# A change to a kernel

A Trainium2 kernel in raw Bass. Each change is traced through the code before it is run; then its result is given, and at the end why.

## The inputs

From the reference program:

~~~python
kernel_name = 'mk_adaln_attn_ffn_d1_seqx_r2_8c72aa'
~~~

The reference program's inputs, by name, type and shape:

~~~text
x: float32 [2, 2048, 512]
cond_1024: float32 [2, 512]
L0_cond_conv_b: float32 [512]
L0_cond_Wp: float32 [512, 128]
L0_cond_bp: float32 [128]
L0_cond_Ws: float32 [512, 64]
L0_cond_bs: float32 [64]
L0_cond_A_log: float32 [64]
L0_cond_dt_log: float32 [64]
L0_cond_Wo: float32 [64, 512]
L0_cond_bo: float32 [512]
L0_attn_ln_g: float32 [512]
L0_attn_ln_b: float32 [512]
L0_attn_W_in: float32 [512, 2048]
L0_attn_conv_w: float32 [1024, 1, 4]
L0_attn_conv_b: float32 [1024]
L0_attn_W_b: float32 [1024, 16]
L0_attn_W_c: float32 [1024, 16]
L0_attn_W_delta: float32 [1024, 1024]
L0_attn_b_delta: float32 [1024]
L0_attn_log_A: float32 [1024, 16]
L0_attn_Dp: float32 [1024]
L0_attn_W_out: float32 [1024, 512]
L0_cond2_base_layer: float32 [512, 512]
L0_cond2_w1: float32 [512, 512]
L0_cond2_b1: float32 [512]
L0_cond2_w2: float32 [512, 8192]
L0_cond2_b2: float32 [8192]
L0_cond2_ln_g: float32 [512]
L0_cond2_ln_b: float32 [512]
L0_ffn_w1: float32 [2048, 512]
L0_ffn_b1: float32 [2048]
L0_ffn_w2: float32 [512, 2048]
L0_ffn_b2: float32 [512]
~~~

## The kernel

This version passes the check below. Parts that the changes do not touch are left out, as marked.

~~~python
from contextlib import ExitStack
import concourse.bass as bass
from concourse import mybir
ALU = mybir.AluOpType
ACT = mybir.ActivationFunctionType
F32 = mybir.dt.float32
BF16 = mybir.dt.bfloat16
AX = mybir.AxisListType
P = 128
B, L, D = 2, 2048, 512
T = 256
NBLK = B * L // T
NT = T // P
KD = D // P
N0 = 64
DI = 1024
ND = DI // P
NS = 16
G = 4
# ... lines 20 to 25 stand in the diff
NY = N0 + 2
EPS = 1e-5
MAGIC = 12582912.0
CAP = 2.0 ** 40
# ... lines 30 to 38 left out
def jobs_of(k, bank):
    return [j for j in BANK if BANK[j] == bank and (k >= 1 or j not in BACK) and (0 <= k < NBLK or j not in TURN)
            and (k < NBLK - 1 or j in BACK + TURN)]
def jobs_before(job, k):
    bank = BANK[job]
    if isinstance(k, int):
        return sum(len(jobs_of(i, bank)) for i in range(-1, k)) + jobs_of(k, bank).index(job)
    mine = jobs_of(1, bank)
    first = len(jobs_of(-1, bank)) + len(jobs_of(0, bank))
    return len(mine) * k + (first - len(mine) + mine.index(job))
def wait(eng, sem, value):
    if isinstance(value, int) and value <= 0:
        return
    eng.wait_ge(sem, value)
def scan_phase(nc, V, big, s_big, vec, xT_in, w_p, w_s, w_o, w_in, w_bc, w_delta, w_out, f_w1, f_w2, c2_w1, c2_w2,
               lr_dram, x2_dram):
    ctx = ExitStack()
    with ctx:
        def sb(name, shape, dt=F32):
            return ctx.enter_context(nc.sbuf_tensor(name, shape, dt))
        def pb(name, shape, dt=F32):
            return ctx.enter_context(nc.psum_tensor(name, shape, dt))
# ... lines 61 to 66 stand in the diff
        Win = big[0][:, :].rearrange("p (k c) -> p k c", k=KD)
        Wbc = sb("Wbc", [P, ND, 2 * NS])
        Wd = big[1][:, :].rearrange("p (k c) -> p k c", k=ND)
        Wout = sb("Wout", [P, ND, D])
        nA = sb("nA", [P, ND, NS])
        ident = sb("ident", [P, P])
        half = sb("half", [P, NT + G])
# ... lines 74 to 84 left out
        zs = sb("zs", [P, 2, NT, DI])
        ln_full = sb("lnbuf", [P, 2 * 2 * T])
        lnbuf = ln_full[:, :].rearrange("p (s t) -> p s t", s=2)
        Mx = big[0][:, 0:4 * DI].rearrange("p (k c) -> p k c", k=4)
        Mz = big[0][:, 4 * DI:5 * DI]
        y0k = big[0][:, 6 * DI:6 * DI + 2 * T].rearrange("p (b t) -> p b t", b=2)
        y0r = sb("y0r", [P, NT, NY])
        y0s = sb("y0s", [P, 2, T + 3])
        xb = sb("xb", [P, 2, ND, T])
        delta = sb("delta", [P, 2, ND, T])
        bcs = st0[0:2 * NS, :]
        Bbc = sb("Bbc", [P, NS, T])
        Cbc = sb("Cbc", [P, NS, T])
# ... lines 98 to 103 stand in the diff
        chunk = [v.rearrange("p (k c) -> p k c", k=KD) for v in (
            delta[:, 0, :, :].rearrange("p a b -> p (a b)"), zs[:, 0, :, :].rearrange("p a b -> p (a b)"),
            xb[:, 0, :, :].rearrange("p a b -> p (a b)"))]
        wfree = Wtap[:, :, :, :].rearrange("p a b c -> p (a b c)")
# ... lines 108 to 114 left out
        MTk = ring[:, 1:RING, :, :].rearrange("p a b c -> p (a b c)")[:, 0:ND * 4 * NY]\
            .rearrange("p (m k n) -> p m k n", m=ND, k=4)
        cond = V[:, V_COND:V_COND + 2 * KD].rearrange("p (d b) -> p d b", b=2)
        NCH = 2 * RANK
        a_ps = [pb(f"a_ps{i}", [P, G, T]) for i in range(2)]
        work = [pb(f"work{i}", [P, 512]) for i in range(2)]
        yT_ps = pb("yT_ps", [P, NT, P])
        abank = [a_ps[i // 2][:, 2 * (i % 2):2 * (i % 2) + 2, :].rearrange("p a b -> p (a b)") for i in range(4)]
        u_full = pb("u_ps", [P, 512])
        u_ps = u_full[:, 0:T]
# ... lines 125 to 147 left out
        s_mxt = sem("s_mxt")
        s_mxs = sem("s_mxs")
        s_mxp = sem("s_mxp")
        s_mxc = sem("s_mxc")
# ... lines 152 to 157 stand in the diff
        s_dmin = sem("s_dmin")
        s_dln = sem("s_dln")
        s_delta = sem("s_delta")
        s_u = sem("s_u")
        s_bx = sem("s_bx")
        s_a = sem("s_a")
        s_scan = sem("s_scan")
        s_hc = sem("s_hc")
        s_tr = sem("s_tr")
# ... lines 167 to 182 left out
        def run_steps(eng, step):
            step(-1, 1, True, False, False)
            step(0, 0, True, False, True)
            with eng.Fori(0, (NBLK - 2) // 2) as i:
                step(2 * i + 1, 1, True, True, True)
                step(2 * i + 2, 0, True, True, True)
            step(NBLK - 1, 1, False, True, True)
            step(NBLK, 0, False, True, False)
        def delta_ready(eng, k, dt):
            eng.wait_ge(s_delta, 4 * k + dt // 2 + 1)
# ... lines 193 to 196 left out
        def _(sp):
# ... lines 198 to 203 left out
            sp.dma_start(big[0][:, :], w_in).then_inc(s_w[3], 16)
            sp.dma_start(Wbc[:, :, :], w_bc).then_inc(s_w[4], 16)
            sp.dma_start(big[1][:, :], w_delta).then_inc(s_w[5], 16)
            sp.dma_start(Wout[:, :, :], w_out).then_inc(s_w[6], 16)
            def step(k, par, front, back, scan):
                n = k + 1
                last = isinstance(k, int) and k == NBLK - 1
                if front and not (isinstance(k, int) and k == NBLK - 2):
# ... lines 212 to 214 left out
                if last:
                    sp.wait_ge(s_scan, NQ * k)
                    sp.dma_start(chunk[0], c2_w1).then_inc(s_cw1, 16)
                    sp.wait_ge(s_gate, ND * k)
                    sp.dma_start(chunk[1], c2_w2[0]).then_inc(s_chunk[0], 16)
                if back:
                    for tt in range(NT):
                        sp.wait_ge(free[BANK[f"WOUT{tt}"]], jobs_before(f"WOUT{tt}", k) + 1)
                        sp.dma_start(x2_dram[bass.ds(k - 1, 1), tt].rearrange("a p d -> (a p) d"),
                                     x2row[:, :]).then_inc(s_st[tt], 16)
                if last:
                    sp.wait_ge(full[BANK["WOUT1"]], jobs_before("WOUT1", k) + 1)
                    for i, w in enumerate((f_w1, f_w2)):
                        sp.dma_start(big[i][:, :], w).then_inc(s_big[i], 16)
                    def keep_row(c):
                        sp.wait_ge(s_rowcp, c + 1)
                        sp.dma_start(lr_dram[c], xw[:, c % 2, :]).then_inc(s_rowst[c % 2], 16)
                    for c in range(1, NCH):
                        if c == 1:
                            sp.wait_ge(full[BANK["WOUT1"]], jobs_before("WOUT1", k) + 1)
                        if c == 2:
                            sp.wait_ge(s_h, 1)
                        if c >= 3:
                            sp.wait_ge(s_row, c - 2)
                            keep_row(c - 3)
                        sp.dma_start(chunk[(c + 1) % 3], c2_w2[c]).then_inc(s_chunk[c % 3], 16)
                    for c in range(NCH - 3, NCH):
                        keep_row(c)
                    for i in range(2):
                        sp.wait_ge(s_rowst[i], 16 * NCH // 2)
# ... lines 245 to 252 stand in the diff
                        sp.dma_start(Bbc[:, G * g:G * g + G, :],
                                     bc_dram[bpar:bpar + 1, G * g:G * g + G, :].to_broadcast([P, G, T]))\
                            .then_inc(s_bl[g], 16)
                    def cload(g):
                        if scan:
                            sp.wait_ge(s_hc, NQ * n - NG + g + 1)
                        sp.dma_start(Cbc[:, G * g:G * g + G, :],
                                     bc_dram[bpar:bpar + 1, NS + G * g:NS + G * g + G, :].to_broadcast([P, G, T]))\
# ... lines 261 to 264 left out
            with sp.Fori(0, (NBLK - 4) // 2) as i:
                step(2 * i + 1, 1, True, True, True)
                step(2 * i + 2, 0, True, True, True)
            step(NBLK - 3, 1, True, True, True)
            step(NBLK - 2, 0, True, True, True)
            step(NBLK - 1, 1, False, True, True)
            step(NBLK, 0, False, True, False)
            sp.wait_ge(s_st[0], 16 * NBLK)
            sp.wait_ge(s_st[1], 16 * NBLK + 16)
        @block.gpsimd
        def _(pool):
            nc.gpsimd.memset(ident[:, :], 1.0).then_inc(s_zero, 1)
            nc.gpsimd.memset(half[:, 0:NT], -0.5).then_inc(s_zero, 1)
            nc.gpsimd.memset(half[:, NT:NT + G], 1.0).then_inc(s_zero, 1)
# ... lines 279 to 281 left out
            nc.gpsimd.memset(carry[:, :, :, :], 0.0).then_inc(s_zero, 1)
# ... lines 283 to 288 left out
            pool.wait_ge(s_zero, 10)
            nc.gpsimd.affine_select(out=ident[:, :], in_=ident[:, :], compare_op=ALU.is_equal, fill=0.0,
                                    base=0, pattern=[[-1, P]], channel_multiplier=1).then_inc(s_ident, 1)
            ident1 = half[:, NT:NT + G].rearrange("p (g o) -> p g o", o=1)
# ... lines 293 to 303 stand in the diff
                            nc.gpsimd.memset(ones, 1.0).then_inc(s_ones, 1)
                        if q == 5:
                            pool.wait_ge(s_cln, 4)
                            for b in range(2):
                                r = nc.gpsimd.tensor_tensor(cs[:, 1, b:b + 1], cs[:, 1, b:b + 1], half[:, 0:1],
                                                            ALU.pow)
                            r.then_inc(s_cpow, 1)
                    if not scan:
                        continue
                    if g == 0:
                        wait(pool, s_xb, 2 * k + (2 if dt >= ND // 2 else 1))
                        wait(pool, s_tr, NQ * k + NG * (dt - 2) + 1)
                        nc.gpsimd.tensor_tensor(xdp[:, dt % 2, :], xb[:, par, dt, :],
                                                V[:, V_DP + dt:V_DP + dt + 1].to_broadcast([P, T]), ALU.mult)\
                            .then_inc(s_xdp, 1)
                    pool.wait_ge(s_scan, NQ * k + q + 1)
                    h = ring[:, q % RING, :, :]
                    nc.gpsimd.tensor_tensor(carry[:, par, dt, G * g:G * g + G].rearrange("p (g o) -> p g o", o=1),
                                            h[:, :, T - 1:T], ident1, ALU.mult).then_inc(s_carry, 1)
# ... lines 323 to 325 left out
                    nc.gpsimd.tensor_tensor(h, h, Cbc[:, G * g:G * g + G, :], ALU.mult).then_inc(s_hc, 1)
            run_steps(pool, step)
        @block.scalar
        def _(act):
            act.wait_ge(s_vec, 16)
            nc.scalar.activation(sc0[0:N0, 0:2], V[0:N0, V_ALOG:V_ALOG + 2], ACT.Exp).then_inc(s_setA, 1)
            act.wait_ge(s_setD, 1)
            nc.scalar.activation(sc0[0:N0, 0:2], sc0[0:N0, 0:2], ACT.Ln, bias=1.0).then_inc(s_setA, 1)
            nc.scalar.activation(nA[:, :, :].rearrange("p a b -> p (a b)"), V[:, V_LOGA:V_LOGA + ND * NS], ACT.Exp)\
                .then_inc(s_setA, 1)
            def step(k, par, front, back, scan):
                n, fp = k + 1, 1 - par
# ... lines 338 to 340 left out
                def prj():
                    ps = take("PRJ")
                    if isinstance(k, int) and k == -1:
                        act.wait_ge(s_setD, 8)
                    nc.scalar.activation(e0[:, :], ps[0:N0, 0:T], ACT.Exp, bias=sc0[0:N0, 4:5]).then_inc(s_e0, 1)
                    wait(act, s_c0, 6 * n)
# ... lines 347 to 375 left out
                def mx_copy():
                    for m in range(ND):
                        act.wait_ge(s_mxp, m + 1)
                        nc.scalar.activation(Mx[0:NY, :, P * m:P * m + P],
                                             abank[2 + m % 2][0:NY, :].rearrange("p (k c) -> p k c", k=4), ACT.Copy)\
                            .then_inc(s_mxc, 1)
                def zcopy(j):
                    ps = take(f"Z{j}")
                    if j == 0:
                        wait(act, s_gate, ND * k)
                    nc.scalar.activation(zs[:, fp, j // 2, 512 * (j % 2):512 * (j % 2) + 512], ps[:, :], ACT.Copy)\
                        .then_inc(free[BANK[f"Z{j}"]], 1)
                def xcopy(j):
                    ps = take(f"XB{j}")
                    for m in range(2):
                        mt = 2 * j + m
                        r = nc.scalar.activation(xb[:, fp, mt, :], ps[:, T * m:T * m + T], ACT.Identity,
                                                 bias=V[:, V_CB + mt:V_CB + mt + 1])
                    r.then_inc(free[BANK[f"XB{j}"]], 1)
                def silu():
                    for j in (ND // 2 - 2, ND // 2 - 1):
                        act.wait_ge(free[BANK[f"XB{j}"]], jobs_before(f"XB{j}", k) + 1)
                    for i in range(2):
                        v = xb[:, fp, 4 * i:4 * i + 4, :].rearrange("p a b -> p (a b)")
                        nc.scalar.activation(v, v, ACT.Silu).then_inc(s_xb, 1)
                def zsilu():
                    for j in range(NT * DI // 512):
                        act.wait_ge(free[BANK[f"Z{j}"]], jobs_before(f"Z{j}", k) + 1)
                    for tt in range(NT):
                        v = zs[:, fp, tt, :]
                        r = nc.scalar.activation(v, v, ACT.Silu)
# ... lines 407 to 413 stand in the diff
                    b = k if late else n
                    if j >= 2:
                        act.wait_ge(s_delta, 4 * b + j - 1)
                    for m in range(2):
                        mt = 2 * j + m
                        bias = V[:, V_BD + mt:V_BD + mt + 1]
                        nc.scalar.activation(lnbuf[:, j % 2, T * m:T * m + T], ps[:, T * m:T * m + T], ACT.Exp,
                                             bias=bias).then_inc(s_dexp, 1)
                        r = nc.scalar.activation(delta[:, par if late else fp, mt, :], ps[:, T * m:T * m + T],
                                                 ACT.Identity, bias=bias)
                    r.then_inc(free[BANK[f"DL{j}"]], 1)
# ... lines 425 to 430 stand in the diff
                                         ps[:, :].rearrange("p (m t) -> p m t", m=2), ACT.Copy)\
                        .then_inc(free[BANK[f"GT{pair}"]], 1)
                def gelu():
                    act.wait_ge(s_h, 1)
# ... lines 435 to 438 left out
                def rowcopy(c):
                    act.wait_ge(s_row, c + 1)
                    if c < 2:
                        act.wait_ge(s_delta, 4 * NBLK)
# ... lines 443 to 450 left out
                             30: [zsilu], 32: [lambda: dexp(2, False)]}
                scan_plan = {2: [lambda: dln(2, True)], 3: [lambda: dexp(3, True)], 4: [lambda: dln(3, True)]}
                turned = {13: 0, 20: 1, 28: 2}
# ... lines 454 to 459 stand in the diff
                    for job in (scan_plan.get(q, []) if scan else []):
                        job()
                    for job in (back_plan.get(q, []) if back else []):
                        job()
                    for job in (next_plan.get(q, []) if front else []):
                        job()
                    if scan and q in turned:
                        gT(turned[q], par)
                    if isinstance(k, int) and k == NBLK - 1:
# ... lines 469 to 473 left out
                    if isinstance(k, int) and k == NBLK and q in (3, 10):
# ... lines 475 to 477 left out
                    if not scan:
                        continue
                    if g == 0:
# ... lines 481 to 490 stand in the diff
        @block.vector
        def _(dve):
            dve.wait_ge(s_setA, 1)
# ... lines 494 to 498 left out
            dve.scalar_tensor_tensor(sc0[0:N0, 2:3], sc0[0:N0, 0:1], -1.0, sc0[0:N0, 1:2], ALU.mult, ALU.mult)\
                .then_inc(s_setD, 1)
            dve.wait_ge(s_setD, 3)
            dve.tensor_scalar(sc0[0:N0, 3:4], sc0[0:N0, 2:3], 1.0, None, ALU.add).then_inc(s_setD, 1)
            dve.wait_ge(s_ident, 1)
            dve.tensor_scalar(nA[:, :, :], nA[:, :, :], -1.0, None, ALU.mult).then_inc(s_setD, 1)
            dve.wait_ge(s_w[0], 16)
            for tap in range(2):
                for d in range(KD):
                    r = dve.tensor_scalar(Wtap[:, tap, d, :], Wp[:, d, :],
                                          V[:, V_TAP + 4 * tap + d:V_TAP + 4 * tap + d + 1], None, ALU.mult)
                r.then_inc(s_setD, 1)
            dve.wait_ge(s_w[2], 16)
            dve.tensor_reduce(mark[0:N0 + 1, :], Wo[0:N0 + 1, :], AX.X, ALU.add).then_inc(s_woc, 1)
            dve.wait_ge(s_woc, 1)
            dve.tensor_scalar(sc0[0:N0 + 1, 5:6], mark[0:N0 + 1, :], 1.0 / D, None, ALU.mult).then_inc(s_woc, 1)
# ... lines 515 to 518 left out
            for d in range(KD):
                r = dve.tensor_scalar(WoTg[:, d, 0:N0 + 1], abank[0][:, P * d:P * d + N0 + 1],
                                      V[:, V_LNG + d:V_LNG + d + 1], None, ALU.mult)
            r.then_inc(s_wog, 1)
            dve.wait_ge(s_biasmm, 1)
            dve.tensor_tensor(sc0[:, 4:5], work[0][:, 0:1], V[:, V_BP:V_BP + 1], ALU.add).then_inc(s_setD, 1)
            def step(k, par, front, back, scan):
                n, fp = k + 1, 1 - par
# ... lines 527 to 529 left out
                def scan0():
# ... lines 531 to 533 left out
                    dve.scalar_tensor_tensor(e0[:, :], ps[0:N0, 0:T], sc0[0:N0, 4:5], e0[:, :],
                                             ALU.add, ALU.max).then_inc(s_c0, 1)
                    dve.wait_ge(s_c0, base + 2)
                    dve.scalar_tensor_tensor(st0[:, :], ps[0:N0, T:2 * T], V[0:N0, V_BS:V_BS + 1], e0[:, :],
                                             ALU.add, ALU.mult).then_inc(free[BANK["PRJ"]], 1)
                    dve.wait_ge(free[BANK["PRJ"]], jobs_before("PRJ", k) + 1)
                    dve.tensor_tensor_scan(st0[:, :], sc0[0:N0, 3:4].to_broadcast([N0, T]), st0[:, :], carry0[:, fp:fp + 1],
                                           ALU.mult, ALU.add).then_inc(s_c0, 1)
# ... lines 542 to 544 left out
                    dve.scalar_tensor_tensor(y0[0:N0, :], st0[:, :], sc0[0:N0, 1:2], c0[:, :],
                                             ALU.mult, ALU.mult).then_inc(s_c0, 1)
# ... lines 547 to 551 left out
                def stats():
# ... lines 553 to 562 left out
                    dve.tensor_scalar(nrm[:, 0, :], mv[:, :, 1], EPS, None, ALU.add).then_inc(s_stat, 1)
                def mx_scale():
                    for m in range(ND):
# ... lines 566 to 568 left out
                        for tap in range(4):
                            r = dve.tensor_scalar(MTk[:, m, tap, :], ps, V[:, V_CW + 4 * m + tap:V_CW + 4 * m + tap + 1],
                                                  None, ALU.mult)
# ... lines 572 to 575 left out
                def dmax(j, late):
                    dve.wait_ge(free[BANK[f"DL{j}"]], jobs_before(f"DL{j}", k - 1 if late else k) + 1)
                    dve.wait_ge(s_dln, 4 * (k if late else n) + j + 1)
                    d = delta[:, par if late else fp, 2 * j:2 * j + 2, :].rearrange("p a b -> p (a b)")
                    dve.tensor_tensor(d, d, lnbuf[:, j % 2, :], ALU.max).then_inc(s_delta, 1)
                def gate(dt, kk, gp):
                    dve.wait_ge(s_tr, NQ * kk + NG * dt + NG)
                    dve.wait_ge(s_zs, kk + 1)
                    if dt % 2 == 0 and (dt > 0 or back):
                        last = f"GT{(dt // 2 - 1) % (ND // 2)}"
                        dve.wait_ge(full[BANK[last]], jobs_before(last, k) + 1)
                    dve.tensor_tensor(gbuf[:, dt % 2, :, :], yT_ps[:, :, :], zs[:, gp, :, P * dt:P * dt + P],
                                      ALU.mult).then_inc(s_gate, 1)
                def cond_norm(part):
                    def over_d(v):
                        return v.rearrange("p (a b) -> p a b", a=1).to_broadcast([P, KD, 2])
                    if part == 0:
                        dve.wait_ge(s_csum, 1)
                        dve.tensor_scalar(cs[:, 0, :], work[0][:, 0:2], 1.0 / D, None, ALU.mult).then_inc(s_cln, 1)
# ... lines 595 to 597 left out
                        dve.tensor_tensor(ct[:, 1, :, :], ct[:, 0, :, :], ct[:, 0, :, :], ALU.mult)\
                            .then_inc(s_cln, 1)
                    elif part == 1:
                        dve.wait_ge(s_csum, 2)
                        dve.tensor_scalar(cs[:, 1, :], work[0][:, 2:4], 1.0 / D, EPS, ALU.mult, ALU.add)\
                            .then_inc(s_cln, 1)
                    else:
                        dve.wait_ge(s_cpow, 1)
                        dve.tensor_tensor(ct[:, 1, :, :], ct[:, 0, :, :], over_d(cs[:, 1, :]), ALU.mult)\
                            .then_inc(s_cln, 1)
                        dve.wait_ge(s_cln, 5)
                        for d in range(KD):
                            dve.tensor_scalar(ct[:, 2, d, :], ct[:, 1, d, :], V[:, V_L2G + d:V_L2G + d + 1],
                                              V[:, V_L2B + d:V_L2B + d + 1], ALU.mult, ALU.add).then_inc(s_cln, 1)
                def bx(q):
                    dt, g = q // NG, q % NG
                    if g == 0:
# ... lines 615 to 625 stand in the diff
                def scans(q):
# ... lines 627 to 638 stand in the diff
                scan_plan = {0: [lambda: dmin(2, True)], 2: [lambda: dmax(2, True), lambda: dmin(3, True)],
                             4: [lambda: dmax(3, True)]}
# ... lines 641 to 646 stand in the diff
                        job()
                    if isinstance(k, int) and k == NBLK - 1 and q in (3, 5, 7):
                        cond_norm((q - 3) // 2)
                    if scan:
# ... lines 651 to 654 left out
                    if back and q == 1:
                        gate(ND - 1, k - 1, fp)
                    if scan and q % NG == 1 and q > 1:
                        gate(q // NG - 1, k, par)
                    if scan:
# ... lines 660 to 662 left out
        def _(pe):
# ... lines 664 to 675 left out
            def step(k, par, front, back, scan):
                n, fp = k + 1, 1 - par
                def weights(i):
                    if isinstance(k, int) and k == -1:
                        pe.wait_ge(s_w[i], 16)
                def give(job):
                    wait(pe, free[BANK[job]], jobs_before(job, k))
# ... lines 683 to 717 left out
                def make_m():
                    weights(3)
                    pe.wait_ge(s_wog, 2)
                    for half in range(2):
                        for m in range(4 * half, 4 * half + 4):
                            for d in range(KD):
                                r = pe.matmul(abank[half][:, NY * (m % 4):NY * (m % 4) + NY], Win[:, d, P * m:P * m + P],
                                              WoTg[:, d, :], start=(d == 0), stop=(d == KD - 1))
                        r.then_inc(s_mxt, 1)
                    for c in range(2):
                        for d in range(KD):
                            r = pe.matmul(abank[2 + c][0:NY, :], WoTg[:, d, :],
                                          Win[:, d, DI + 512 * c:DI + 512 * c + 512],
                                          start=(d == 0), stop=(d == KD - 1))
                        r.then_inc(s_mz, 1)
                def turn_m():
                    for m in range(ND):
# ... lines 735 to 737 left out
                        else:
                            pe.wait_ge(s_mxc, m - 1)
# ... lines 740 to 742 left out
                def x(j, m):
                    if j == 0 and m == 0:
                        pe.wait_ge(free[BANK["YB"]], jobs_before("YB", k) + 1)
                        if isinstance(k, int) and k == -1:
                            pe.wait_ge(s_mxc, ND)
# ... lines 748 to 759 left out
                def bc():
                    ps = give("BC")
                    weights(4)
                    pe.wait_ge(s_xb, 2 * n + 2)
                    for d in range(ND):
                        r = pe.matmul(ps[0:2 * NS, 0:T], Wbc[:, d, :], xb[:, fp, d, :],
                                      start=(d == 0), stop=(d == ND - 1))
# ... lines 767 to 792 left out
                def turn_states(q, kk):
                    dt, g = q // NG, q % NG
                    if g == 0:
                        wait(pe, s_gate, ND * kk + dt)
                        pe.wait_ge(s_xdp, ND * kk + dt + 1)
# ... lines 798 to 807 left out
                def turn_gated(pair, kk):
                    ps = give(f"GT{pair}")
                    pe.wait_ge(s_gate, ND * kk + 2 * pair + 2)
# ... lines 811 to 814 left out
                def cond_sum(part):
                    if part == 0:
                        pe.wait_ge(s_ones, 1)
                        pe.wait_ge(free[0], jobs_before("DL2", NBLK - 2) + 1)
# ... lines 819 to 842 left out
                plan = {0: [("n", prj, 0), ("n", prj, 1)], 1: [("n", prj, 2)],
                        3: [("b", turn_gated, ND // 2 - 1, k - 1)], 4: [("b", wout, 0, 0)],
# ... lines 845 to 857 left out
                if isinstance(k, int) and k == 0:
                    pe.wait_ge(s_w[6], 16)
                wanted = {"b": back, "s": scan, "n": front}
                for q in range(NQ):
                    if isinstance(k, int) and k == -1 and q == 7:
                        make_m()
                    if isinstance(k, int) and k == -1 and q == 11:
# ... lines 865 to 867 left out
                    if scan and q >= 1 and q % NG == 0:
# ... lines 869 to 872 left out
                    if isinstance(k, int) and k == NBLK - 1:
# ... lines 874 to 880 left out
                    if isinstance(k, int) and k == NBLK and q in (0, 7):
                        factor_row(NCH - LATE + (q > 0))
                    if scan and q % NG:
                        turn_states(q - 1, k)
            run_steps(pe, step)
def ffn_phase(nc, V, big, s_big, x_in, x2_dram, lr_dram, c2_b2, base, b1, b2, out):
    ctx = ExitStack()
    with ctx:
        def sb(name, shape, dt=F32):
            return ctx.enter_context(nc.sbuf_tensor(name, shape, dt))
        def pb(name, shape, dt=F32):
            return ctx.enter_context(nc.psum_tensor(name, shape, dt))
        def sem(name):
            return ctx.enter_context(nc.semaphore(name))
# ... lines 895 to 905 left out
        with setup:
            def tb(name, shape, dt=F32):
                return setup.enter_context(nc.sbuf_tensor(name, shape, dt))
# ... lines 909 to 936 left out
                                        base=0, pattern=[[-1, P]], channel_multiplier=1).then_inc(z["sel"], 1)
                pool.wait_ge(z["sel"], 1)
                nc.gpsimd.tensor_copy(identb[:, :], ident[:, :]).then_inc(z["sel"], 1)
            @block.scalar
            def _(act):
                for i, q in enumerate((q1, q2)):
                    act.wait_ge(s_big[i], 16)
                    nc.scalar.activation(q[:, :, :].rearrange("p a b -> p (a b)"), big[i][:, :], ACT.Abs,
                                         accum_out=mq[:, i:i + 1]).then_inc(z["abs"], 1)
                for i in range(2):
                    act.wait_ge(z["q"], 3 * i + 3)
                    for c in range(NPART):
                        v = big[i][:, PART * c:PART * c + PART]
# ... lines 950 to 969 left out
            def _(dve):
                def scales(i):
                    dve.wait_ge(z["sum"], i + 1)
                    dve.tensor_scalar(mq[:, 2 + i:3 + i], psW[:, i:i + 1], 1.0 / (D * F), EPS, ALU.mult, ALU.max)\
# ... lines 974 to 976 left out
                    dve.tensor_scalar(mq[:, 6 + i:7 + i], mq[:, 2 + i:3 + i], 1.0 / 127.0, None, ALU.mult)\
                        .then_inc(z["q"], 1)
                def cut(i, c):
                    n = NPART * i + c
                    v = big[i][:, PART * c:PART * c + PART]
# ... lines 982 to 989 left out
                for b in range(2):
                    dve.tensor_tensor(lr[:, b, :, :], lr[:, b, :, :], lrb[:, :, :], ALU.add).then_inc(z["lrb"], 1)
                dve.wait_ge(s["base"], 16)
                dve.wait_ge(z["sel"], 2)
                for d in range(KD):
                    r = dve.tensor_tensor(basew[:, d, P * d:P * d + P], basew[:, d, P * d:P * d + P], ident[:, :],
                                          ALU.add)
                r.then_inc(z["eye"], 1)
                dve.wait_ge(z["eye"], 1)
                for b in range(2):
                    for d in range(KD):
                        i = KD * b + d
                        dve.wait_ge(z["lay"], i + 1)
                        dve.tensor_tensor(lay[:, b, d, :], psA[i % 2][:, :], basew[:, d, :], ALU.add)\
# ... lines 1004 to 1048 left out
        def is_tile(j):
            return not isinstance(j, int) or 0 <= j < NTILE
        def rows_of(t, j):
            return t[bass.ds(j, 1)].rearrange("a p d -> (a p) d")
        def dcount(j, p):
            return 8 * (j - p) + 16 if not isinstance(j, int) else 16 * (j // 2) + 16
        @block.sync
        def _(sp):
            def load(j, p):
                wait(sp, g["x2"], j - 1)
# ... lines 1059 to 1073 left out
        def _(pool):
            def add(j, c):
# ... lines 1076 to 1078 left out
                wait(pool, g["x2t"], j - 3)
                wait(pool, g["x2b"], j - 3)
                nc.gpsimd.tensor_tensor(x2[:, c, :], xp[:, p, :], xx[:, p, :], ALU.add).then_inc(g["x2"], 1)
            def add_b2(j, c):
                pool.wait_ge(g["x2"], j + 1)
                wait(pool, g["or"], j - 1)
                nc.gpsimd.tensor_tensor(x2b[:, c % 2, :], x2[:, c, :], b2r[:, :], ALU.add).then_inc(g["x2b"], 1)
# ... lines 1086 to 1100 left out
        def _(pe):
            def turn_x2(j, c):
                pe.wait_ge(g["x2"], j + 1)
                wait(pe, g["qhT"], 2 * (j - 3))
                wait(pe, g["x2T"], j)
# ... lines 1106 to 1108 left out
            def product_x3(j, batch):
                pe.wait_ge(g["x2T"], j + 1)
                wait(pe, g["rt"], j)
# ... lines 1112 to 1114 left out
            def turn_qa(j):
                pe.wait_ge(g["qa"], j + 1)
                wait(pe, g["qhT"], 2 * (j - 2))
# ... lines 1118 to 1120 left out
            def product_h(j):
                pe.wait_ge(g["qaT"], j + 1)
                wait(pe, g["hb"], j)
# ... lines 1124 to 1138 left out
            def product_o(j):
                wait(pe, g["or"], j)
# ... lines 1141 to 1160 left out
        def _(act):
            def turn_x2(j):
                act.wait_ge(g["x2t"], j + 1)
                wait(act, g["x3"], j)
                nc.scalar.activation(x2T[:, :, :], t_ps[:, :, :], ACT.Copy).then_inc(g["x2T"], 1)
            def step(j, c):
# ... lines 1167 to 1170 left out
                if is_tile(j + 3):
                    act.wait_ge(g["x3"], j + 4)
                    wait(act, g["p1"], 5 * (j + 2))
                    wait(act, g["sq2"], j + 1)
# ... lines 1175 to 1182 left out
                if is_tile(j + 3):
                    act.wait_ge(g["p1"], 5 * (j + 3) + 5)
                    wait(act, g["qa"], j + 3)
# ... lines 1186 to 1189 left out
                if is_tile(j + 1):
                    act.wait_ge(g["p2"], 5 * (j + 1) + 5)
                    wait(act, g["qh"], j + 1)
# ... lines 1193 to 1197 left out
        def _(dve):
            def mean_square(m, width, ssum, done, j):
                dve.wait_ge(g[ssum], j + 1)
                dve.tensor_scalar(m[:, 2:3], m[:, 0:1], 1.0 / width, EPS, ALU.mult, ALU.add).then_inc(g[done], 1)
            def factors(m, smax, done, j, wi):
# ... lines 1203 to 1205 left out
                dve.tensor_scalar(m[:, 4:5], m[:, 1:2], m[:, 3:4], 1e-5, ALU.mult, ALU.max).then_inc(g[done], 1)
                dve.wait_ge(g[done], base + 2)
                dve.reciprocal(m[:, 5:6], m[:, 4:5]).then_inc(g[done], 1)
                dve.tensor_scalar(m[:, 7:8], m[:, 4:5], mq[:, 6 + wi:7 + wi], None, ALU.mult).then_inc(g[done], 1)
                dve.wait_ge(g[done], base + 4)
                dve.tensor_scalar(m[:, 6:7], m[:, 5:6], 127.0, m[:, 3:4], ALU.mult, ALU.mult).then_inc(g[done], 1)
            def step(j, c):
                p = (c + 1) % 2
                if is_tile(j + 1):
                    dve.wait_ge(g["h"], j + 2)
                    wait(dve, g["ht"], j)
                    dve.scalar_tensor_tensor(hb[:, p, :], h_ps[:, :], m1[:, p, 7:8], b1r[:, :],
                                             ALU.mult, ALU.add).then_inc(g["hb"], 1)
                if is_tile(j + 2):
                    dve.wait_ge(g["qat"], j + 3)
                    wait(dve, g["h"], j + 2)
                    dve.tensor_copy(qaT[:, :, :], th_ps[:, 0:KD, :]).then_inc(g["qaT"], 1)
                if is_tile(j):
                    dve.wait_ge(g["ht"], j + 1)
                    wait(dve, g["qht"], 2 * j)
                    dve.tensor_scalar(qh[:, :], ht[:, :], MAGIC, 127.0, ALU.subtract, ALU.min).then_inc(g["qh"], 1)
                    for half, ps in enumerate((th_ps, t2_ps)):
                        dve.wait_ge(g["qht"], 2 * j + half + 1)
                        wait(dve, g["o"], j)
                        dve.tensor_copy(qhT[:, 8 * half:8 * half + 8, :], ps[:, :, :]).then_inc(g["qhT"], 1)
# ... lines 1231 to 1244 left out
                if is_tile(j + 3):
                    dve.wait_ge(g["rt"], j + 4)
                    wait(dve, g["qat"], j + 3)
                    dve.tensor_scalar(qa[:, :], rt[:, :], MAGIC, 127.0, ALU.subtract, ALU.min).then_inc(g["qa"], 1)
                if is_tile(j):
                    dve.wait_ge(g["o"], j + 1)
                    dve.wait_ge(g["x2b"], j + 1)
                    wait(dve, s_os[c % 2], dcount(j, c % 2) - 16)
                    dve.scalar_tensor_tensor(orow[:, c % 2, :], o_ps[:, :], m2[:, c % 2, 7:8], x2b[:, c % 2, :],
                                             ALU.mult, ALU.add).then_inc(g["or"], 1)
            run_steps(dve, step)
def build(nc, a):
    x2_dram = nc.dram_tensor("x2_rows", (NBLK, NT, P, D), F32, kind="Internal").ap()
    lr_dram = nc.dram_tensor("lr_rows", (2 * RANK, 2, D), F32, kind="Internal").ap()
    with ExitStack() as ctx:
        V = ctx.enter_context(nc.sbuf_tensor("V", [P, NV], F32))
        big = [ctx.enter_context(nc.sbuf_tensor(f"big{i}", [P, KD * F], F32)) for i in range(2)]
        s_big = [ctx.enter_context(nc.semaphore(f"s_big{i}")) for i in range(2)]
# ... lines 1263 to 1302 left out
        "f_w1": tiles(i["L0_ffn_w1"].T).reshape(P, KD * F), "f_w2": tiles(i["L0_ffn_w2"].T).reshape(P, KF * D),
# ... lines 1304 to 1314 left out
~~~

## The check

Each version is built for the chip and then run in the instruction-level simulator with its race detector on. The run must end, and the outputs must be finite and agree with the reference within bounds. A version can fail by a data race, a semaphore race, a deadlock, NaN or inf, wrong values, a read of memory that it has not written, or a refusal by the build. The simulator fills memory that was never written with NaN and refuses most reads of bytes that still belong to an earlier tile. The race detector takes semaphore waits and drains, with what follows from them, as order. Queue order serves between TensorE's matmuls and transposes, except in the row-tile case below; on another engine it does not order a compute instruction's write after an earlier compute instruction's read, whatever the distance. It also counts as data races, when nothing orders them, two engines on one PSUM bank and 32-partition quadrant, reads included; two matmuls from different row tiles of one tiling mode into one bank and quadrant; and two Pool instructions in which different Q7 cores both read or both write the same 16 partitions, the cores being counted from each operand's start partition. A wait on an engine's compute instruction covers its earlier compute instructions. Most reads of SBUF or PSUM bytes last written under another tensor's name are refused, padding included.

## Change 1, to the kernel above

~~~diff
--- before.py
+++ after.py
@@ -20,6 +20,8 @@
 NG = NS // G
 NQ = ND * NG
 RING = 4
+NCOL = NG + ND - 1
+FIRST = (29, 6)
 F = 2048
 KF = F // P
 RANK = 8
@@ -61,6 +63,7 @@
         def sem(name):
             return ctx.enter_context(nc.semaphore(name))
         bc_dram = nc.dram_tensor("bc_rows", (2, 2 * NS, T), F32, kind="Internal").ap()
+        b0_dram = nc.dram_tensor("b0_row", (2, NS), F32, kind="Internal").ap()
         Wtap = sb("Wtap", [P, 2, KD, 2 * N0])
         Ws = sb("Ws", [P, KD, N0])
         Wo = sb("Wo", [P, D])
@@ -98,6 +101,11 @@
         ring = sb("ring", [P, RING, G, T])
         Wp = ring[:, 0, 0:2, :].rearrange("p a (b c) -> p (a b) c", c=2 * N0)
         carry = sb("carry", [P, 2, ND, NS])
+        spare = big[0][:, 7 * DI:8 * DI]
+        B0 = spare[:, 0:2 * NS].rearrange("p (b s) -> p b s", b=2)
+        a0 = spare[:, 64:64 + ND // 2 * NS].rearrange("p (d s) -> p d s", s=NS)
+        u0 = spare[:, 128:128 + ND // 2]
+        first = spare[:, 256:256 + ND * NS].rearrange("p (d s) -> p d s", s=NS)
         xdp = sb("xdp", [P, 2, T])
         gbuf = sb("gbuf", [P, 2, NT, P])
         x2row = sb("x2row", [P, D])
@@ -152,6 +160,12 @@
         s_xb = sem("s_xb")
         s_zs = sem("s_zs")
         s_bcw = sem("s_bcw")
+        s_b0l = sem("s_b0l")
+        s_a0 = sem("s_a0")
+        s_a0e = sem("s_a0e")
+        s_first = sem("s_first")
+        s_col0 = sem("s_col0")
+        s_aclr = sem("s_aclr")
         s_bl = [sem(f"s_bl{g}") for g in range(NG)]
         s_cl = [sem(f"s_cl{g}") for g in range(NG)]
         s_dexp = sem("s_dexp")
@@ -245,8 +259,11 @@
                 if front:
                     bpar = 1 - par
                     sp.wait_ge(free[BANK["BC"]], jobs_before("BC", k) + 1)
+                    sp.dma_start(b0_dram[bpar].rearrange("(n o) -> n o", o=1), bcs[0:NS, 0:1]).then_inc(s_bcw, 16)
                     sp.dma_start(bc_dram[bpar], bcs[:, :]).then_inc(s_bcw, 16)
-                    sp.wait_ge(s_bcw, 16 * n + 16)
+                    sp.wait_ge(s_bcw, 32 * n + 32)
+                    wait(sp, s_first, 2 * n - 2)
+                    sp.dma_start(B0[:, bpar, :], b0_dram[bpar:bpar + 1, :].to_broadcast([P, NS])).then_inc(s_b0l, 16)
                     def bload(g):
                         if scan:
                             sp.wait_ge(s_bx, NQ * n - NG + g + 1)
@@ -293,11 +310,44 @@
             def rstd(n):
                 pool.wait_ge(s_stat, 2 * n + 2)
                 nc.gpsimd.tensor_tensor(nrm[:, 1, :], nrm[:, 0, :], half[:, 0:NT], ALU.pow).then_inc(s_rstd, 1)
+            def first_col(half, n, bp):
+                if half == 0:
+                    pool.wait_ge(s_b0l, 16 * n + 16)
+                pool.wait_ge(s_delta, 4 * n + 2 * half + 2)
+                pool.wait_ge(s_xb, 2 * n + half + 1)
+                wait(pool, s_first, 2 * n + half)
+                lo, hi = ND // 2 * half, ND // 2 * half + ND // 2
+                d0 = delta[:, bp, lo:hi, 0:1]
+                nc.gpsimd.tensor_tensor(a0[:, :, :], d0.to_broadcast([P, ND // 2, NS]), nA[:, lo:hi, :], ALU.mult)\
+                    .then_inc(s_a0, 1)
+                nc.gpsimd.tensor_tensor(u0[:, :].rearrange("p (d o) -> p d o", o=1), d0, xb[:, bp, lo:hi, 0:1], ALU.mult)\
+                    .then_inc(s_a0, 1)
+                wait(pool, s_col0, NCOL * (n - 1) + (NG + ND // 2 - 1 if half == 0 else NCOL))
+                pool.wait_ge(s_a0, 4 * (2 * n + half) + 2)
+                nc.gpsimd.tensor_tensor(first[:, lo:hi, :], u0[:, :].rearrange("p (d o) -> p d o", o=1)
+                                        .to_broadcast([P, ND // 2, NS]),
+                                        B0[:, bp, :].rearrange("p (d s) -> p d s", d=1).to_broadcast([P, ND // 2, NS]),
+                                        ALU.mult).then_inc(s_a0, 1)
+            def first_sum(half, n, bp):
+                lo, hi = ND // 2 * half, ND // 2 * half + ND // 2
+                pool.wait_ge(s_a0e, 2 * n + half + 1)
+                nc.gpsimd.tensor_tensor(a0[:, :, :], a0[:, :, :], carry[:, bp, lo:hi, :], ALU.mult).then_inc(s_a0, 1)
+                pool.wait_ge(s_a0, 4 * (2 * n + half) + 4)
+                nc.gpsimd.tensor_tensor(first[:, lo:hi, :], first[:, lo:hi, :], a0[:, :, :], ALU.add)\
+                    .then_inc(s_first, 1)
             def step(k, par, front, back, scan):
                 for q in range(NQ):
                     dt, g = q // NG, q % NG
                     if front and q == 8:
                         rstd(k + 1)
+                    if scan and q == FIRST[1]:
+                        first_col(1, k, par)
+                    if scan and q == FIRST[1] + 1:
+                        first_sum(1, k, par)
+                    if front and q == FIRST[0]:
+                        first_col(0, k + 1, 1 - par)
+                    if front and q == FIRST[0] + 1:
+                        first_sum(0, k + 1, 1 - par)
                     if isinstance(k, int) and k == NBLK - 1:
                         if q == 0:
                             pool.wait_ge(full[BANK["PRJ"]], jobs_before("PRJ", k - 1) + 1)
@@ -407,7 +457,7 @@
                     r.then_inc(s_zs, 1)
                 def bc():
                     ps = take("BC")
-                    wait(act, s_bcw, 16 * n)
+                    wait(act, s_bcw, 32 * n)
                     nc.scalar.activation(bcs[:, :], ps[0:2 * NS, 0:T], ACT.Copy).then_inc(free[BANK["BC"]], 1)
                 def dexp(j, late):
                     ps = take(f"DL{j}", k - 1 if late else k)
@@ -425,6 +475,10 @@
                 def dln(j, late):
                     act.wait_ge(s_dmin, 4 * (k if late else n) + j + 1)
                     nc.scalar.activation(lnbuf[:, j % 2, :], lnbuf[:, j % 2, :], ACT.Ln, bias=1.0).then_inc(s_dln, 1)
+                def first_exp(half, b):
+                    act.wait_ge(s_a0, 4 * (2 * b + half) + 1)
+                    v = a0[:, :, :].rearrange("p a b -> p (a b)")
+                    nc.scalar.activation(v, v, ACT.Exp).then_inc(s_a0e, 1)
                 def gT(pair, gp):
                     ps = take(f"GT{pair}")
                     nc.scalar.activation(xb[:, gp, 2 * pair:2 * pair + 2, :],
@@ -454,6 +508,10 @@
                 back_plan = {6: [lambda: gT(ND // 2 - 1, fp)], 9: [lambda: wout(0)], 11: [lambda: wout(1)]}
                 for q in range(NQ + 1):
                     dt, g = q // NG, q % NG
+                    if scan and q == FIRST[1] + 1:
+                        first_exp(1, k)
+                    if front and q == FIRST[0] + 1:
+                        first_exp(0, k + 1)
                     if isinstance(k, int) and k == -1 and q == 13:
                         mz_copy()
                         mx_copy()
@@ -481,10 +539,11 @@
                         delta_ready(act, k, dt)
                     if isinstance(k, int) and k == 0 and q == 0:
                         act.wait_ge(s_setD, 8)
+                        act.wait_ge(s_aclr, 3)
                     wait(act, s_scan, NQ * k + q - 1)
                     for i in range(G):
                         s = G * g + i
-                        r = nc.scalar.activation(a_ps[q % 2][:, i, :], delta[:, par, dt, :], ACT.Exp,
+                        r = nc.scalar.activation(a_ps[q % 2][:, i, 1:T], delta[:, par, dt, 1:T], ACT.Exp,
                                                  scale=nA[:, dt, s:s + 1])
                     r.then_inc(s_a, 1)
             run_steps(act, step)
@@ -615,11 +674,21 @@
                         delta_ready(dve, k, dt)
                         dve.wait_ge(s_xb, 2 * k + (2 if dt >= ND // 2 else 1))
                         wait(dve, s_bx, NQ * k + q)
-                        dve.tensor_tensor(u_ps, delta[:, par, dt, :], xb[:, par, dt, :], ALU.mult).then_inc(s_u, 1)
+                        dve.tensor_tensor(u_ps[:, 1:T], delta[:, par, dt, 1:T], xb[:, par, dt, 1:T], ALU.mult).then_inc(s_u, 1)
+                        if isinstance(k, int) and k == 0:
+                            dve.wait_ge(s_aclr, 1)
                         dve.wait_ge(s_u, ND * k + dt + 1)
                     wait(dve, s_tr, NQ * k + q + 1 - RING)
                     if dt == 0:
                         dve.wait_ge(s_bl[g], 16 * k + 16)
+                    if g == 0 and dt in (0, ND // 2):
+                        dve.wait_ge(s_first, 2 * k + (2 if dt else 1))
+                    if dt == 0:
+                        dve.tensor_copy(Bbc[:, G * g:G * g + G, 0], first[:, 0, G * g:G * g + G]).then_inc(s_col0, 1)
+                        dve.wait_ge(s_col0, NCOL * k + g + 1)
+                    elif g == 0:
+                        dve.tensor_copy(Bbc[:, :, 0], first[:, dt, :]).then_inc(s_col0, 1)
+                        dve.wait_ge(s_col0, NCOL * k + NG + dt)
                     dve.tensor_tensor(ring[:, q % RING, :, :],
                                       u_ps.rearrange("p (a t) -> p a t", a=1).to_broadcast([P, G, T]),
                                       Bbc[:, G * g:G * g + G, :], ALU.mult).then_inc(s_bx, 1)
@@ -627,12 +696,10 @@
                     dt, g = q // NG, q % NG
                     dve.wait_ge(s_a, NQ * k + q + 1)
                     dve.wait_ge(s_bx, NQ * k + q + 1)
-                    for i in range(G):
-                        s = G * g + i
-                        r = dve.tensor_tensor_scan(ring[:, q % RING, i, :], a_ps[q % 2][:, i, :],
-                                                   ring[:, q % RING, i, :], carry[:, par, dt, s:s + 1],
-                                                   ALU.mult, ALU.add)
-                    r.then_inc(s_scan, 1)
+                    dve.tensor_tensor_scan(ring[:, q % RING, :, :].rearrange("p g t -> p (g t)"),
+                                           a_ps[q % 2][:, :, :].rearrange("p g t -> p (g t)"),
+                                           ring[:, q % RING, :, :].rearrange("p g t -> p (g t)"), 0.0,
+                                           ALU.mult, ALU.add).then_inc(s_scan, 1)
                 next_plan = {4: [gates0], 5: [scan0], 8: [stats], 13: [keep_y0],
                              24: [lambda: dmin(0, False)], 25: [lambda: dmax(0, False)],
                              26: [lambda: dmin(1, False)], 27: [lambda: dmax(1, False)]}
@@ -641,6 +708,10 @@
                 for q in range(NQ):
                     if isinstance(k, int) and k == -1 and q == 12:
                         mx_scale()
+                        dve.memset(u_ps[:, 0:1], 1.0).then_inc(s_aclr, 1)
+                        dve.wait_ge(s_mxc, ND)
+                        for i in range(2):
+                            dve.memset(a_ps[i][:, :, 0:1], 0.0).then_inc(s_aclr, 1)
                     for job in (scan_plan.get(q, []) if scan else []):
                         job()
                     for job in (next_plan.get(q, []) if front else []):
~~~

### Trace

1. The diff, hunk by hunk.
- Constants: `NCOL = NG + ND - 1` = 11, `FIRST = (29, 6)`.
- New DRAM tensor `b0_dram`, (2, 16).
- `spare = big[0][:, 7 * DI:8 * DI]`, with `B0`, `a0`, `u0` and `first` carved from it.
- Six semaphores: `s_b0l`, `s_a0`, `s_a0e`, `s_first`, `s_col0`, `s_aclr`.
- SP: a second `s_bcw` DMA (wait 32n+32), then the `B0` broadcast load.
- Pool: `first_col` and `first_sum`, called at q 6/7 for half 1 of block k and q 29/30 for half 0 of block k+1.
- ACT: the `s_bcw` wait becomes 32n; `first_exp` is added; the exponentials write columns 1:T only, and step 0 waits `s_aclr` 3.
- DVE `bx`: u columns 1:T, waits on `s_first`, and copies of `first` into column 0 of `Bbc`.
- DVE `scans`: four scans become one of length G*T with initial 0.0.
- DVE setup: memsets of column 0 in `u_ps` and both `a_ps`.

2. Arithmetic of the joined scan. Column 0 of each of the four segments has a = 0, so the state restarts there at `ring[..., 0]`. That value is u[0] * Bbc[..., 0] = 1.0 * first. `first` is delta0*x0*B0 + exp(delta0*nA)*carry, which is the old first step with `carry` as the initial value. The values close, provided `first` holds those bytes when copied.

3. `s_bcw`. Does 32n+32 cover both DMAs? Each step adds 32, and SP waits for the full count before it loads and before the next step, so increments of two steps do not mix. ACT's 32n before rewriting `bcs` covers both reads of block n-1. DVE rewrites `st0` in `scan0` of a later step. The last wait on that path could be in left-out lines, but at q 0 of step k DVE waits `s_bl[g]` 16k+16, and that load is issued after the `s_bcw` wait. That closes the second reader too.

4. `s_b0l`. Load n is issued after `wait(sp, s_first, 2 * n - 2)`, so the Pool wait for load n-2 is past, but this leaves the Pool wait for load n-1. That one is past too, as ACT's BC copy of step n-1 sits behind exponentials gated by `s_scan`, hence by `bx`, hence by `s_first` 2n-1, which Pool posts after its wait of 16n. This depends on BC being late in ACT's plan, whose line is left out; nothing printed contradicts it. The slot `B0[:, bpar]` is reused at n+2, after `s_first` 2n+2, when both halves have read it.

5. `s_first` and `s_a0` counts. Each half adds 4 to `s_a0` (two products, outer product, carry product) and 1 to `s_first`. For n = 0, half 0: `first_exp` waits 1, the outer product waits 2, the sum waits 4. Half 1 waits 5, 6, 8. DVE asks for 2k+1 at dt 0 and 2k+2 at dt 4; these match. `s_col0` per block: 4 copies at dt 0, then 7, making 11. Half 0 of block n waits 11(n-1)+7, when dt 0..3 of the previous block are copied; half 1 waits 11n, when the whole previous block is copied. Both fit.

6. Could it deadlock? Half 1 needs `s_delta` 4k+4, which is `dmax(3, True)` at DVE q 4; DVE needs `s_first` 2k+2 only for q 16. Half 0 needs `s_delta` 4n+2, which is `dmax(1, False)` at q 27, before Pool's q 29. `first_exp` at ACT q 7 or 30 waits only on Pool's first product. No cycle appears. At k = -1, DVE's wait `s_mxc` 8 is met by ACT's q 13, which follows PE's `turn_m` and DVE's finished `mx_scale`; no loop is printed.

7. `carry`. Half 1 reads `carry[:, par, 4:8]` before Pool rewrites it at q ≥ 16. That write waits `s_scan`, which follows `bx`, which waits `s_first` 2k+2, so the read is over. The half 0 case has the same chain with 2k+1.

8. Legality. Pool's new operands are all SBUF, each starting at partition 0. The DVE copies are SBUF to SBUF. The memsets of `u_ps` and `a_ps` write fp32 PSUM, which DVE may do. The scan takes `a_ps` as its one PSUM tensor input, within the Trainium skill's PSUM limit of one such input for VectorE.

9. Who else owns `spare`? `big[0]` has KD*F = 4*2048 = 8192 columns, and 8*DI = 8192, so `spare` is columns 7168..8191. `Mx` takes 0..4095, `Mz` 4096..5119, and `y0k` 6144..6655. At the start `Win` covers it all, read by `make_m` at PE q 7 of step -1. The `B0` load follows `free[BANK["BC"]]`; BC follows `make_m` on PE, so the head of the kernel closes.

10. The tail. In step NBLK-1 = 15 SP executes
`sp.wait_ge(full[BANK["WOUT1"]], jobs_before("WOUT1", k) + 1)` and then
`sp.dma_start(big[i][:, :], w).then_inc(s_big[i], 16)`.
For i = 0 this writes columns 0..8191, the whole of `spare` included. In the old kernel block 15 had no front, so the projections no longer needed `big[0]`. Now `first` is needed by the scan of block 15. Is the DMA held until that scan is done?

11. SP's waits before it in step 15 are `s_scan` NQ*15 = 480 and `s_gate` 120 (blocks 0 to 14 only), the `free` counts of WOUT0 and WOUT1, and the `full` count of WOUT1. WOUT1 of step 15 is the output row of block 14. ACT's `back_plan` takes it at q 11: `11: [lambda: wout(1)]`. PE's exact slot is left out, but ACT's queue is in order and its exponentials for q = 11 onwards in step 15 come after that take. Thus WOUT1 is full before `s_a` reaches 480+12, and before scan 11.

12. DVE at q = 16, dt = 4 waits `s_tr` 480+16+1-4 = 493, then runs `dve.tensor_copy(Bbc[:, :, 0], first[:, dt, :])`; likewise at q = 20, 24, 28 for dt 5, 6, 7. Thirteen states of block 15 must be turned first, so these copies come after WOUT1 is full. Nothing printed between SP's wait and the f_w1 DMA depends on `s_col0` or `s_bx` of block 15. No DVE wait covers `s_big[0]` either, and waiting for it would be wrong data anyway. The DMA write to `first[:, 4:8, :]` (columns 7168+256+64 = 7488..7551) and DVE's reads are unordered. Depending on when WOUT1 comes in PE's plan, the Pool writes of half 1 at q 6 and 7 and the copies of dt 1..3 may also overlap it.

13. Weighing. The counts, arithmetic and head of the kernel hold. The f_w1 load over `spare` is unordered with the block 15 copies on every schedule, since its gate is the output of block 14. The bytes would probably also become weights, giving wrong finite values in the last block, but the race detector meets the overlapping DMA and DVE read first. The forecast is a data race in SBUF on `big[0]`.

Verdict before the run: it fails with a data race (chance of passing: 4 in 100).

### Result

The version failed with a data race.

~~~text
RaceCondition: Single-core race (core 0)
READ(big0) without proper synchronization with prior op WRITE(big0) that updates s_big0 to 16, but this READ only waited on s_big0 >= 0. The prior op is SDMA packets on HWDGE queue of SP (qSPDynamicHW) engines 0,1,2,3,4,5,6,7,8,9,10,11,12,13,14,15 (#232 on engine 0).
Prior Instruction I-312 :  SP DMACopy wait:S[bank_full1]>=202 out=[dt.float32@big0_set:[[8192, 128], [1, 8192]]] in=[dt.float32@in_f_w1_set:[[8192, 128], [1, 8192]]] queue=qSPDynamicHW mode=Copy oob_is_err=True cce_op=AluOpType.bypass single_packet=False ant_dge_precooked=True  update:S[s_big0]+=16
Current Instruction I-4330 : DVE TensorCopy wait:S[s_tr]>=489 out=[dt.float32@Bbc_set:[[4096, 128], [256, 16]]] in=[dt.float32@big0_set+7472:[[8192, 128], [1, 16]]]  update:S[s_col0]++1
Prior Instruction Traceback:
  File
~~~

## Trying a fix

Steps 10 to 12 found it: I-312 is the `f_w1` load. I-4330 reads column 7472 = 7168+256+3·16, so dt 3; `s_tr` 489 gives q 12. The load must follow `s_col0` 176; waiting in place likely starves chunk loads, so it moves behind them. The traceback is cut.

~~~diff
--- before.py
+++ after.py
@@ -239,6 +239,5 @@
                 if last:
                     sp.wait_ge(full[BANK["WOUT1"]], jobs_before("WOUT1", k) + 1)
-                    for i, w in enumerate((f_w1, f_w2)):
-                        sp.dma_start(big[i][:, :], w).then_inc(s_big[i], 16)
+                    sp.dma_start(big[1][:, :], f_w2).then_inc(s_big[1], 16)
                     def keep_row(c):
                         sp.wait_ge(s_rowcp, c + 1)
@@ -257,4 +256,6 @@
                     for i in range(2):
                         sp.wait_ge(s_rowst[i], 16 * NCH // 2)
+                    sp.wait_ge(s_col0, NCOL * NBLK)
+                    sp.dma_start(big[0][:, :], f_w1).then_inc(s_big[0], 16)
                 if front:
                     bpar = 1 - par
~~~

`s_col0` 176 is posted by the dt 7 copy of block 15, the last reader of `first`; through `s_first` it also covers Pool and `first_exp`. The wait stands behind the row stores, so no chunk load hangs on it, and the FFN still waits for `s_big[0]` 16. Blocks up to 14 ran without a reported race. What remains is a left-out user of `s_big[0]`, or wrong values that the race hid; both look unlikely. Chance of passing: 86 in 100.

The patched version passed the check.

The run confirms that no race remains in the simulator; the patched version was not run on a chip. The patch cures the fault: `f_w1` now waits for the last copy from `first`. It gives up the overlap of that load with block 15's scan and with the row stores. The cause's "likely starves chunk loads" guesses at left-out lines, and no run tested it.

## Why change 1 failed

The Trainium skill's overview decides the case: unsynchronised access by two agents to the same memory is a real hazard, so a VectorE read and a DMA write from SP of the same bytes need a semaphore order. Before the change no printed line used columns 7168 to 8191 for block 15's scan. A chip is exposed too: weights could replace `first`. Chip values were not run.

The trace in hindsight. The forecast was right, and steps 10 to 12 decided it. Step 12 is too wide in its last sentence, and step 13 with it: SP also waits for the `free` count of WOUT1, which ACT drains at q 11, after its q 10 wait for `s_scan` 480+9 = 489. The copies of dt 1 and dt 2 are therefore done before the load, and only those of dt 3 to 7 are unordered with it. The run stopped at the dt 3 copy, which step 12 listed only as a possible overlap; the dt 4 to 7 copies that it put first were not reported. Step 4 rested on BC's place in ACT's left-out plan, and step 11 noted that PE's slot for WOUT1 is left out. The pass of the patched version met no fault at step 4's place in the simulator. The wrong values that step 13 called probable were not shown, since the run ended at the race.

To carry over. When a change keeps live data in a spare part of a buffer, find every later write that reaches those bytes, a whole-buffer load included, and check that it is ordered after the last use of the new data, not only after the old users' reads.
